# A change to a kernel

A Trainium2 kernel in raw Bass. Each change is traced through the code before it is run; then its result is given, and at the end why.

## The inputs

From the reference program:

~~~python
kernel_name = 'mk_flamingo_gated_d2_seqx_r4_7be636'
~~~

The reference program's inputs, by name, type and shape:

~~~text
x: float32 [16, 112, 256]
ctx_1024: float32 [16, 375, 256]
mask_BxS2_ik0: int32 [16, 375]
g_xattn: float32 [2]
g_ffn: float32 [2]
L0_xattn_ln_t_g: float32 [256]
L0_xattn_ln_t_b: float32 [256]
L0_xattn_ln_a_g: float32 [256]
L0_xattn_ln_a_b: float32 [256]
L0_xattn_Wq: float32 [256, 256]
L0_xattn_bq: float32 [256]
L0_xattn_Wk: float32 [256, 256]
L0_xattn_bk: float32 [256]
L0_xattn_Wv: float32 [256, 256]
L0_xattn_bv: float32 [256]
L0_xattn_ln_p_g: float32 [256]
L0_xattn_ln_p_b: float32 [256]
L0_ffn_router_DE: float32 [256, 8]
L0_ffn_w1_eDF: float32 [8, 256, 704]
L0_ffn_w3_eDF: float32 [8, 256, 704]
L0_ffn_w2_eFD: float32 [8, 704, 256]
L0_ffn_ws1_DF: float32 [256, 704]
L0_ffn_ws3_DF: float32 [256, 704]
L0_ffn_ws2_FD: float32 [704, 256]
L1_xattn_w1_w: float32 [256, 256]
L1_xattn_w1_b: float32 [256]
L1_xattn_w2_w: float32 [256, 512]
L1_xattn_w2_b: float32 [256]
L1_ffn_Wr: float32 [256, 8]
L1_ffn_rb: float32 [8]
L1_ffn_W1: float32 [8, 256, 512]
L1_ffn_W2: float32 [8, 512, 256]
L1_ffn_W3: float32 [8, 256, 512]
L1_ffn_Ws1: float32 [256, 512]
L1_ffn_Ws2: float32 [512, 256]
L1_ffn_Ws3: float32 [256, 512]
~~~

## The kernel

This version passes the check below. Parts that the changes do not touch are left out, as marked.

~~~python
from contextlib import ExitStack
import concourse.bass as bass
from concourse import mybir
F32 = mybir.dt.float32
I32 = mybir.dt.int32
ACT = mybir.ActivationFunctionType
ALU = mybir.AluOpType
AX_X = mybir.AxisListType.X
P = 128
NB, T, S, D = 16, 112, 375, 256
KD = D // P
SJ = 3
# ... lines 13 to 19 left out
E = 8
# ... lines 21 to 23 left out
GT = 4
GN = GT * T
FIRST, LAST = -4, NB + 5
VECTORS, SMALL = 6, 11
class Layer:
    def __init__(self, n, F, K):
        self.n, self.F, self.K = n, F, K
        self.FC = -(-F // P)
        self.tiles = NB * T * K // P + E - 1
        self.halves = -(-F // 512)
        self.FH = F // self.halves
        self.early = NB // GT - n
        self.loop_hi = 4 + (self.tiles - 4) // 4 * 4
    def half(self, c):
        return self.rows(c) <= P // 2
    def rows(self, c):
        return min(P, self.F - c * P)
LAYERS = (Layer(0, 704, 1), Layer(1, 512, 2))
# ... lines 42 to 44 left out
    def take(self, *shape):
        n = 1
        for s in shape:
            n *= s
        for part in self.parts:
            t, a, b = part
            if a + n <= b:
                part[1] = a + n
                v = t[:, a:a + n]
                if len(shape) == 2:
                    v = v.rearrange("p (a b) -> p a b", a=shape[0])
                if len(shape) == 3:
                    v = v.rearrange("p (a b c) -> p a b c", a=shape[0], b=shape[1])
                if len(shape) == 4:
                    v = v.rearrange("p (a b c d) -> p a b c d", a=shape[0], b=shape[1], c=shape[2])
                return v
        raise ValueError("arena is full")
class Count:
    def __init__(self, sem, start=0):
        self.sem, self.start = sem, start
    def at(self, value):
        return value + self.start if self.start else value
class Steps:
    def __init__(self, count):
        self.sem, self.n, self.base = count.sem if count else None, 0, 0
    def one(self):
        self.n += 1
        return 1
    def total(self):
# ... lines 74 to 79 stand in the diff
    return not isinstance(value, int) or value > 0
def upto(value, most):
# ... lines 82 to 84 left out
def tile_of(t, b):
    return t[0:T, bass.ds(b, 1), :].rearrange("p a d -> p (a d)")
def flamingo(nc, x, ctx, mask, g_xattn, g_ffn, ln_t_g, ln_t_b, ln_a_g, ln_a_b, Wq, bq, Wk, bk, Wv, bv, ln_p_g,
# ... lines 88 to 93 left out
    with stack:
        def sb(name, cols, dt=F32):
# ... lines 96 to 101 left out
        xn_rows = [nc.dram_tensor(f"xn_rows{l.n}", [NB, T, D], F32, kind="Internal").ap() for l in LAYERS]
        WCOLS = LAYERS[0].F * 4 * E + LAYERS[0].FC * D * E
        W = sb("expert_weights", WCOLS)
        xs_t = sb("x_stream", NB * D)
        xnT_t = sb("xn_turned", KD * NB * T)
        R = sb("work", 7936)
# ... lines 108 to 110 left out
        ps = stack.enter_context(nc.psum_tensor("ps", [P, 8, 512], F32))
        xs = xs_t[:, :].rearrange("p (b d) -> p b d", b=NB)
        xnT = xnT_t[:, :].rearrange("p (k n) -> p k n", k=KD)
        def expert_views(l):
            n13 = E * 4 * l.F
            gu = W[:, 0:n13].rearrange("p (e m k f) -> p e m k f", e=E, m=2, k=KD)
            back = W[:, n13:n13 + E * l.FC * D].rearrange("p (e c d) -> p e c d", e=E, c=l.FC)
# ... lines 118 to 123 left out
        ident = f.take(P)
        ones = f.take(P)
        before = f.take(T)
# ... lines 127 to 148 left out
        def one_layer(kind, name, l):
            return Count(sem(f"{kind}{l.n}_{name}"))
# ... lines 151 to 154 left out
        A, B = [], []
        for l in LAYERS:
# ... lines 157 to 239 left out
            if l.n == 0:
                m.midT_s = Arena((R, 0, 2688)).take(l.FC, GN)
                sar = Arena((R, 3072, 5888))
# ... lines 243 to 254 left out
            sar = Arena(*spare[0]) if l.n == 0 else Arena((R, 0, 7936), (W, used1, used1 + 4096))
            m.ohc = sar.take(NB * l.K, P)
            m.tab = sar.take(NB * l.K, (2 - l.n) * l.tiles)
            m.oht = m.tab[:, :, 0:l.tiles] if l.n == 0 else sar.take(NB * l.K, l.tiles)
            early = m.ohc.rearrange("p n c -> p (n c)")
            (m.sel, m.eq, m.oh0, m.oh1, m.both, m.acc, m.acc2, m.tot, m.rank) = (
                early[:, j * NB * E:(j + 1) * NB * E].rearrange("p (b e) -> p b e", e=E) for j in range(9))
            m.mx = sar.take(NB)
            m.lk, m.lw = sar.take(2, NB), sar.take(2, NB)
            m.rev = sar.take(E)
            m.thr = sar.take(14)
            m.cmp = sar.take(E, 14)
# ... lines 267 to 272 stand in the diff
            m.pad_i = sar.take(l.tiles).bitcast(I32)
            m.colf = sar.take(P)
            m.tcmp = sar.take(l.tiles, E)
            m.dest = sar.take(NB * l.K)
            m.rev_i, m.thr_i, m.tile_i, m.dest_i = (sar.take(n).bitcast(I32) for n in (E, 14, l.tiles, NB * l.K))
# ... lines 278 to 294 left out
            m.iota_done = one_layer("f", "iota_done", l)
            m.up_copied = one_layer("f", "up_copied", l)
            m.disp_sel = one_layer("f", "disp_sel", l)
            m.ranks_read = one_layer("f", "ranks_read", l)
# ... lines 299 to 301 left out
            m.gate_ready = one_layer("f", "gate_ready", l)
            m.own_dve = one_layer("f", "own_dve", l)
# ... lines 304 to 309 stand in the diff
                m.midT_d = one_layer("f", "midT_d", l)
            else:
# ... lines 312 to 317 left out
            m.gate_done = both_layers("f_gate_done", l, NB // GT * l0.FC)
# ... lines 319 to 352 left out
        def load_expert(eng, l, e4, s):
# ... lines 354 to 356 left out
            back = W[:, E * 4 * l.F:E * (4 * l.F + l.FC * D)]
            for m_, w in ((0, g_w), (1, u_w)):
                src = w.rearrange("e d f -> (e d) f")[bass.ds(e4 * (D // 4), D), :].rearrange("(k p) f -> p k f", p=P)
                eng.dma_start(gu[:, bass.ds(e4 + 2 * m_, 2)], src).then_inc(s.sem, 16)
            full = l.F // P
            rows = b_w.rearrange("e f d -> (e f) d")
# ... lines 363 to 369 left out
        DMAS = [3 + (l.F % P > 0) for l in LAYERS]
        def attention_left(eng, l):
            a = A[l.n]
            eng.wait_ge(a.final_read.sem, a.final_read.at(NB))
            eng.wait_ge(a.logits_ready.sem, a.logits_ready.at(NB))
            eng.wait_ge(a.xnT_ready.sem, a.xnT_ready.at(NB))
# ... lines 376 to 386 left out
        def load_shared(eng, l):
# ... lines 388 to 391 left out
            for k_, w in ((0, g_w), (1, u_w)):
                rows = w.rearrange("(k p) f -> p k f", p=P)
# ... lines 394 to 407 left out
        def _(sp):
# ... lines 409 to 411 left out
            def ctx_load(l, b):
# ... lines 413 to 423 left out
                rows = ctx[b].rearrange("(p j) d -> p (j d)", j=SJ)
# ... lines 425 to 501 left out
            def back(j, u):
                if due(j - 3):
                    sp.wait_ge(m.fin_ready.sem, m.fin_ready.at(j - 3))
                src = yg[1][0:2 * NB * T, :].rearrange("(k n) d -> n k d", k=2)[bass.ds(j * T, T)]
                sp.dma_start(m.fin[0:T, u], src).then_inc(fin_in[u].sem, 16)
# ... lines 507 to 519 left out
        def _(act):
# ... lines 521 to 552 left out
            def attention(l):
                a = A[l.n]
                def body(i, u):
# ... lines 556 to 624 left out
                    if has(b):
                        act.wait_ge(a.router_done.sem, a.router_done.at(b + 1))
                        nc.scalar.activation(tile_of(logits, b), ps[0:T, 3, 264:264 + E], ACT.Copy,
                                             scale=1.0 if l.n == 0 else SCALE).then_inc(a.logits_ready.sem, 1)
# ... lines 629 to 641 left out
            def first_chunk(l, c):
                m = B[l.n]
                r = l.rows(c)
                act.wait_ge(m.gate_done.sem, m.gate_done.at(c + 1))
                if c > 1:
                    act.wait_ge(m.mid_ready.sem, m.mid_ready.at(c - 1))
                nc.scalar.activation(m.silu_s[c % 2][0:r], ps[0:r, 0, 0:GN], ACT.Silu).then_inc(m.silu_ready.sem, 1)
                if l.half(c):
                    up = ps[r:2 * r, 0, 0:GN]
                else:
                    act.wait_ge(m.up_done.sem, m.up_done.at(c + 1))
                    up = ps[0:r, 1, 0:GN]
                nc.scalar.copy(m.midT_s[0:r, c], up).then_inc(m.up_copied.sem, 1)
            def gates(l):
                m = B[l.n]
                act.wait_ge(m.lk_ready.sem, m.lk_ready.at(1))
                nc.scalar.activation(token_w[0:T].rearrange("p b k -> p k b")[:, 0:l.K], m.lw[0:T, 0:l.K], ACT.Sigmoid
                                     ).then_inc(m.gate_ready.sem, 1)
            def shared(l, late=False):
                a, m = A[l.n], B[l.n]
                def group(g):
                    for c in range(l.FC):
                        n = g * l.FC + c
                        r = l.rows(c)
                        act.wait_ge(m.gate_done.sem, m.gate_done.at(n + 1))
                        if due(n - 1):
                            act.wait_ge(m.mid_ready.sem, m.mid_ready.at(n - 1))
                        nc.scalar.activation(m.silu_s[c % 2][0:r], ps[0:r, c % 2, 0:GN], ACT.Silu
                                             ).then_inc(m.silu_ready.sem, 1)
                        if g == 1 or late:
                            if l.half(c):
                                up = ps[r:2 * r, c % 2, 0:GN]
                            else:
# ... lines 675 to 687 stand in the diff
                m = B[l.n]
                C1 = 4
# ... lines 690 to 698 stand in the diff
                            if h == 0:
                                if due(i * l.halves):
                                    act.wait_ge(m.rmid_ready.sem, m.rmid_ready.at(i * l.halves))
                            if l.n == 0 and h == 0 and isinstance(i, int) and i == 0:
                                act.wait_ge(m.slots_ready.sem, m.slots_ready.at(1))
# ... lines 704 to 710 stand in the diff
                            act.wait_ge(m.rout_done.sem, m.rout_done.at(i))
                        nc.scalar.copy(m.midT[:, 0:C1], ps[:, 5, :].rearrange("p (c t) -> p c t", c=C1)
                                       ).then_inc(m.midT_a.sem, 1)
                turn(0, 0)
                run_tiles(act, l, body, 0)
            setup(LAYERS[0])
            attention(LAYERS[0])
            shared(LAYERS[0])
            routed(LAYERS[0])
            act.wait_ge(B[0].rout_done.sem, B[0].rout_done.at(LAYERS[0].tiles))
# ... lines 721 to 727 left out
        def _(pe):
            mm = nc.tensor.matmul
# ... lines 730 to 787 left out
            def attention(l):
                a = A[l.n]
                def body(i, u):
# ... lines 791 to 804 left out
                    if isinstance(i, int) and due(upto(i - 5, NB)):
                        pe.wait_ge(a.xnT_ready.sem, a.xnT_ready.at(upto(i - 5, NB)))
# ... lines 807 to 832 left out
                    if has(b):
# ... lines 834 to 840 left out
                        for k in range(KD):
                            ins = mm(ps[0:T, 7, 0:D], a.crossT[:, k], w[:, k], start=(k == 0), stop=(k == KD - 1))
                        ins.then_inc(a.final_done.sem, 1)
                    b, v = i - 1, (u - 1) % 4
                    if has(b):
# ... lines 846 to 848 left out
                        for k in range(KD):
                            for j in range(SJ):
# ... lines 851 to 856 stand in the diff
                    if due(upto(i + 2, NB)):
                        pe.wait_ge(a.q_ready.sem, a.q_ready.at(upto(i + 2, NB)))
                    if isinstance(i, int) and due(upto(b, NB)):
                        pe.wait_ge(a.logits_ready.sem, a.logits_ready.at(upto(b, NB)))
                    if has(b):
                        pe.wait_ge(a.xnT_ready.sem, a.xnT_ready.at(b + 1))
                        for k in range(KD):
                            ins = mm(ps[0:T, 3, 264:264 + E], xnT[:, k, b * T:(b + 1) * T], route_w[l.n][:, k], start=(k == 0),
# ... lines 865 to 898 left out
            def first_chunk(l, c):
                a, m = A[l.n], B[l.n]
                r = l.rows(c)
                if c == 0:
                    pe.wait_ge(m.shared_in.sem, m.shared_in.at(32 + 32 * l.half(l.FC - 1)))
                    pe.wait_ge(a.kT_ready.sem, a.kT_ready.at(NB))
                    pe.wait_ge(a.xnT_ready.sem, a.xnT_ready.at(GT))
                else:
                    pe.wait_ge(m.silu_ready.sem, m.silu_ready.at(c))
                    pe.wait_ge(m.up_copied.sem, m.up_copied.at(c))
# ... lines 909 to 911 left out
                for half, done in ((0, m.gate_done), (1, m.up_done)):
# ... lines 913 to 915 left out
                    ins.then_inc(done.sem, 1)
            def both(l, g, c, bank):
                m = B[l.n]
                r = l.rows(c)
                for k in range(KD):
                    ins = mm(ps[0:2 * r, bank, 0:GN], m.ws_mix[:, k], xnT[:, k, g * GN:(g + 1) * GN],
                             start=(k == 0), stop=(k == KD - 1))
                ins.then_inc(m.gate_done.sem, 1)
            def ranks(l):
# ... lines 925 to 1012 stand in the diff
                        u = u % 4
                        pe.wait_ge(g_in[u].sem, g_in[u].at(16 * (i // 4 + 1)
# ... lines 1015 to 1024 stand in the diff
                        pe.wait_ge(m.gT_ready.sem, m.gT_ready.at(i + 1))
                        for half, free, done in ((0, m.rsilu_ready, m.rgate_done), (1, m.rmid_ready, m.rup_done)):
                            for h in range(l.halves):
# ... lines 1028 to 1040 stand in the diff
                            if due(i):
                                pe.wait_ge(m.midT_d.sem, m.midT_d.at(i))
                        if due(i - 1):
                            pe.wait_ge(m.y_ready.sem, m.y_ready.at(i - 1))
                        for c in range(l.FC):
                            r = l.rows(c)
                            w = wback[l.n][0:r, bass.ds(e, 1), c, :].rearrange("p a d -> p (a d)")
                            ins = mm(ps[:, 7, 0:D], m.midT[0:r, c], w, start=(c == 0), stop=(c == l.FC - 1))
                        ins.then_inc(m.rout_done.sem, 1)
                    if has(i, l.tiles):
                        pe.wait_ge(m.rmid_ready.sem, m.rmid_ready.at((i + 1) * l.halves))
                        if due(i):
# ... lines 1053 to 1069 stand in the diff
            v_.memset(mv, 1.0).then_inc(init_dve, 1)
            v_.memset(uvar, 1.0).then_inc(init_dve, 1)
            def masks(a):
# ... lines 1073 to 1076 left out
            def weights_before(a):
# ... lines 1078 to 1080 left out
                v_.tensor_tensor(bq_c, bq_c, ps[:, 4, 0:2], ALU.add).then_inc(bias_own, 1)
                v_.tensor_tensor(bk_c, bk_c, ps[:, 4, 2:4], ALU.add).then_inc(bias_own, 1)
# ... lines 1083 to 1099 left out
            def attention(l):
# ... lines 1101 to 1104 left out
                def body(i, u):
# ... lines 1106 to 1112 left out
                    def newton(n):
# ... lines 1114 to 1121 left out
                        else:
                            v_.scalar_tensor_tensor(rstd[:, w1, :] if n == 5 else guess, newt, ROOT[n // 3][1], guess,
                                                    ALU.add, ALU.mult).then_inc(chain.sem, chain.one())
                    newton(0)
                    b, v = i, u
                    if has(b):
# ... lines 1128 to 1130 left out
                        else:
# ... lines 1132 to 1137 left out
                            v_.tensor_tensor_reduce(a.probs[0:T], ps[0:T, 4, 0:S], a.mask_add[0:T, v % 2],
                                                    1.0, -BIG, ALU.add, ALU.max, smax[0:T]).then_inc(own.sem, own.one())
# ... lines 1140 to 1191 left out
                    if has(b) and l.n == 0:
# ... lines 1193 to 1196 left out
                        v_.scalar_tensor_tensor(tile_of(xs, b), a.cross[0:T, w1], rstd[0:T, w1, 3:4], tile_of(xs, b),
                                                ALU.mult, ALU.add).then_inc(a.x_done.sem, 1)
# ... lines 1199 to 1226 left out
                    if l.n == 0:
                        v_.tensor_scalar(uvar[:, 0:5], mv[:, w, 0:5, 1], EPS, None, ALU.add
                                         ).then_inc(own.sem, own.one())
                        v_.tensor_scalar(uvar[:, 5:6], mv[:, w, 5:6, 1], 1.0 + EPS, EPS * EPS, ALU.mult,
                                         ALU.add).then_inc(own.sem, own.one())
                    else:
                        v_.tensor_scalar(uvar, mv[:, w, :, 1], EPS, None, ALU.add).then_inc(own.sem, own.one())
                    dve.wait_ge(own.sem, own.total())
                    v_.tensor_scalar(guess.bitcast(I32), uvar.bitcast(I32), -0.5, float(0x5f1ffff9), ALU.mult,
                                     ALU.add).then_inc(chain.sem, chain.one())
                def final(b, v):
                    dve.wait_ge(a.final_done.sem, a.final_done.at(b + 1))
                    dve.wait_ge(own.sem, own.total())
                    if l.n == 0:
                        if due(b - 1):
                            dve.wait_ge(a.x_done.sem, a.x_done.at(b - 1))
                        v_.scalar_tensor_tensor(a.cross[0:T, v % 2], ps[0:T, 7, 0:D], rinv[0:T, v:v + 1],
                                                a.vbias[0:T], ALU.mult, ALU.add).then_inc(a.final_read.sem, 1)
                    else:
# ... lines 1246 to 1249 left out
                        v_.scalar_tensor_tensor(tile_of(xs, b), ps[0:T, 7, 0:D], rinv[0:T, v:v + 1],
                                                tile_of(xs, b), ALU.mult, ALU.add).then_inc(a.final_read.sem, 1)
                def tail(i, u):
                    b = i + 2
                    if l.n == 1 and has(b):
                        dve.wait_ge(a.xpart_done.sem, a.xpart_done.at(b + 1))
                        dve.wait_ge(a.xb_ready.sem, a.xb_ready.at(b + 1))
                        v_.scalar_tensor_tensor(tile_of(xs, b), ps[0:T, 7, D:2 * D], tanh_a, tile_of(xs, b), ALU.mult,
                                                ALU.add).then_inc(a.xpart_read.sem, 1)
                loop(body)
            def results(l, g):
# ... lines 1261 to 1274 stand in the diff
                def over_e(v):
# ... lines 1276 to 1282 stand in the diff
                for k in range(l.K):
                    oh = (m.oh0, m.oh1)[k]
                    v_.tensor_reduce(m.mx[0:T], m.sel[0:T], AX_X, ALU.max).then_inc(own.sem, own.one())
# ... lines 1286 to 1291 stand in the diff
                    v_.tensor_reduce(m.mx[0:T], m.eq[0:T], AX_X, ALU.max).then_inc(own.sem, own.one())
                    dve.wait_ge(own.sem, own.total())
                    v_.tensor_tensor(oh[0:T], m.eq[0:T], over_e(m.mx[0:T]), ALU.is_equal).then_inc(own.sem, own.one())
                    dve.wait_ge(own.sem, own.total())
                    if k + 1 < l.K:
                        v_.scalar_tensor_tensor(be(m.sel), be(oh), -BIG, be(m.sel), ALU.mult, ALU.add
# ... lines 1298 to 1300 left out
                    v_.tensor_reduce(m.lk[0:T, k], m.acc[0:T], AX_X, ALU.add).then_inc(own.sem, own.one())
                    dve.wait_ge(own.sem, own.total())
                if l.K == 1:
                    v_.tensor_copy(m.both[0:T], m.oh0[0:T]).then_inc(m.disp_sel.sem, 1)
                    v_.tensor_copy(m.lw[0:T, 0], m.lk[0:T, 0]).then_inc(m.lk_ready.sem, 1)
                else:
                    v_.tensor_tensor(m.both[0:T], m.oh0[0:T], m.oh1[0:T], ALU.add).then_inc(m.disp_sel.sem, 1)
# ... lines 1308 to 1313 left out
                v_.tensor_copy(m.colf[0:T], m.col_i[0:T]).then_inc(own.sem, own.one())
                dve.wait_ge(m.disp_pe.sem, m.disp_pe.at(1))
# ... lines 1316 to 1322 stand in the diff
                dve.wait_ge(own.sem, own.total())
                src, dst = m.acc, m.acc2
                d = 1
                while d < NB:
                    v_.tensor_copy(dst[0:T, 0:d], src[0:T, 0:d]).then_inc(own.sem, own.one())
                    v_.tensor_tensor(dst[0:T, d:NB], src[0:T, d:NB], src[0:T, 0:NB - d], ALU.add
# ... lines 1329 to 1337 left out
                v_.tensor_reduce(m.ntile[0:T], m.cmp[0:T], AX_X, ALU.add).then_inc(own.sem, own.one())
# ... lines 1339 to 1343 left out
                while d < E:
                    v_.tensor_copy(c2[0:T, 0:d], c1[0:T, 0:d]).then_inc(own.sem, own.one())
                    v_.tensor_tensor(c2[0:T, d:E], c1[0:T, d:E], c1[0:T, 0:E - d], ALU.add).then_inc(own.sem, own.one())
# ... lines 1347 to 1355 left out
                v_.tensor_tensor(src[0:T], dst[0:T], m.rank[0:T], ALU.add).then_inc(own.sem, own.one())
                dve.wait_ge(own.sem, own.total())
                v_.tensor_tensor(dst[0:T], src[0:T], over_b(c2[0:T]), ALU.add).then_inc(own.sem, own.one())
# ... lines 1359 to 1370 left out
                v_.tensor_reduce(m.texp[0:T], m.tcmp[0:T], AX_X, ALU.add).then_inc(own.sem, own.one())
# ... lines 1372 to 1379 left out
                v_.tensor_scalar(m.padz[0:T], m.tile_no[0:T], 1.0, float(P), ALU.add, ALU.mult).then_inc(own.sem, own.one())
# ... lines 1381 to 1384 left out
                v_.tensor_reduce(m.tlf[0:T], m.oht[0:T], AX_X, ALU.add).then_inc(own.sem, own.one())
# ... lines 1386 to 1394 left out
                if l.n == 0:
                    dve.wait_ge(m.gate_ready.sem, m.gate_ready.at(1))
                    gates = token_w[0:T, :, 0:1].to_broadcast([T, n, l.tiles])
                    v_.tensor_tensor(m.tab[0:T, :, l.tiles:2 * l.tiles], m.oht[0:T], gates, ALU.mult
                                     ).then_inc(own.sem, own.one())
                    dve.wait_ge(own.sem, own.total())
# ... lines 1401 to 1417 stand in the diff
                if l.n == 1:
                    v_.tensor_scalar(m.second, m.slotf, float(NB * T), -float(NB * T), ALU.is_ge, ALU.mult
                                     ).then_inc(own.sem, own.one())
# ... lines 1421 to 1452 stand in the diff
                    if has(i, l.tiles):
                        u = u % 4
# ... lines 1455 to 1460 left out
                        v_.tensor_copy(m.yo[:, u % 2], ps[:, 7, 0:D]).then_inc(m.y_ready.sem, 1)
                def body(i, u):
                    if has(i, l.tiles):
                        for h in range(l.halves):
                            dve.wait_ge(m.rsilu_ready.sem, m.rsilu_ready.at(i * l.halves + h + 1))
                            dve.wait_ge(m.rup_done.sem, m.rup_done.at(i * l.halves + h + 1))
# ... lines 1467 to 1470 left out
                            if l.n == 0:
                                v_.scalar_tensor_tensor(mid, ps[:, 2 + h, 0:l.FH], m.gslot[:, bass.ds(i, 1)], silu,
# ... lines 1473 to 1478 stand in the diff
                        if due(i):
                            dve.wait_ge(m.rout_done.sem, m.rout_done.at(i))
                        v_.tensor_copy(m.midT[:, 4], ps[:, 6, 0:P])
                        r = l.rows(5)
                        v_.tensor_copy(m.midT[0:r, 5], ps[0:r, 6, P:2 * P]).then_inc(m.midT_d.sem, 1)
                run_tiles(dve, l, body, 0)
            masks(A[0])
            attention(LAYERS[0])
# ... lines 1487 to 1499 left out
            def add(j, u):
# ... lines 1501 to 1503 left out
                v_.scalar_tensor_tensor(xt, m.fin[0:T, u, 0], tw[:, 0:1], xt, ALU.mult, ALU.add
                                   ).then_inc(own.sem, own.one())
                dve.wait_ge(own.sem, own.total())
                v_.scalar_tensor_tensor(xt, m.fin[0:T, u, 1], tw[:, 1:2], xt, ALU.mult, ALU.add
                                        ).then_inc(m.fin_ready.sem, 1)
            n = own.n
            with dve.Fori(0, GT * l.early - 3, 4) as r:
                own.base = r
# ... lines 1512 to 1518 stand in the diff
        @block.gpsimd
        def _(pool):
            g_ = nc.gpsimd
            g_.memset(ident, 0.0).then_inc(ident_ready, 1)
            g_.memset(ones, 1.0).then_inc(ident_ready, 1)
            pool.wait_ge(ident_ready, 2)
            g_.affine_select(out=ident, in_=ident, compare_op=ALU.not_equal, fill=1.0, base=0, pattern=[[-1, P]],
# ... lines 1526 to 1555 left out
            def middle(l, g, c, copied):
                m = B[l.n]
                r = l.rows(c)
                pool.wait_ge(m.silu_ready.sem, m.silu_ready.at(g * l.FC + c + 1))
                pool.wait_ge(m.up_copied.sem, m.up_copied.at(copied + c + 1))
                g_.tensor_tensor(m.midT_s[0:r, c], m.silu_s[c % 2][0:r], m.midT_s[0:r, c], ALU.mult
                                 ).then_inc(m.mid_ready.sem, 1)
            def dispatch(l):
                a, m = A[l.n], B[l.n]
                attention_left(pool, l)
                g_.iota(m.rev_i, pattern=[[-1, E]], base=E, channel_multiplier=0).then_inc(m.iota_done.sem, 1)
                g_.iota(m.thr_i, pattern=[[P, 14]], base=0, channel_multiplier=0).then_inc(m.iota_done.sem, 1)
                g_.iota(m.tile_i, pattern=[[1, l.tiles]], base=0, channel_multiplier=0).then_inc(m.iota_done.sem, 1)
                g_.iota(m.dest_i, pattern=[[T, NB], [NB * T, l.K]], base=1, channel_multiplier=1
                        ).then_inc(m.iota_done.sem, 1)
                g_.iota(m.pad_i, pattern=[[P, l.tiles]], base=NB * T * l.K + 1, channel_multiplier=1
                        ).then_inc(m.iota_done.sem, 1)
                g_.iota(m.col_i, pattern=[[1, P]], base=0, channel_multiplier=0).then_inc(m.iota_done.sem, 1)
# ... lines 1574 to 1576 left out
            def routed(l):
# ... lines 1578 to 1580 left out
                rows = xn_rows[l.n].rearrange("b t d -> (b t) d")
# ... lines 1582 to 1638 left out
~~~

## The check

Each version is built for the chip and then run in the instruction-level simulator with its race detector on. The run must end, and the outputs must be finite and agree with the reference within bounds. A version can fail by a data race, a semaphore race, a deadlock, NaN or inf, wrong values, a read of memory that it has not written, or a refusal by the build. The simulator fills memory that was never written with NaN and refuses most reads of bytes that still belong to an earlier tile.

## Change 1, to the kernel above

~~~diff
--- before.py
+++ after.py
@@ -74,6 +74,11 @@
         return self.n if isinstance(self.base, int) else self.base + self.n
 def kv_slot(l, b):
     return b % 4 if l.n == 0 else (4, 6, 7, 5, 0, 1, 2, 3)[b % KV1]
+def read_order(l):
+    return (1, 2, 0, 3) if l.n == 0 else (1, 0, 2, 3)
+def table_bank(part):
+    c = (part + 1) // 2
+    return (c + 1) % 2 + (0 if part % 2 else 2)
 def ups(l, g, c):
     return g * (l.FC - l.half(l.FC - 1)) + c + 1
 def due(value):
@@ -267,6 +272,7 @@
             m.ntile, m.cum, m.cum2 = sar.take(E), sar.take(E), sar.take(E)
             m.posf = sar.take(NB * l.K)
             m.tlf, m.pmf = sar.take(NB * l.K), sar.take(NB * l.K)
+            m.found = sar.take((2 - l.n) * l.tiles)
             m.slotf, m.second = sar.take(l.tiles), sar.take(l.tiles)
             m.tile_no, m.texp = sar.take(l.tiles), sar.take(l.tiles)
             m.padf, m.padz = sar.take(l.tiles), sar.take(l.tiles)
@@ -304,6 +310,7 @@
             m.tab_ready = one_layer("f", "tab_ready", l)
             m.tab_done = one_layer("f", "tab_done", l)
             m.tab_read = one_layer("f", "tab_read", l)
+            m.dest_done = one_layer("f", "dest_done", l)
             m.slots_ready = one_layer("f", "slots_ready", l)
             if l.n == 0:
                 m.late_in = one_layer("f", "late_in", l)
@@ -675,13 +682,14 @@
                                 act.wait_ge(m.up_done.sem, m.up_done.at(ups(l, g, c)))
                                 up = ps[0:r, 2 + c % 2, 0:GN]
                             nc.scalar.copy(m.midT_s[0:r, c], up).then_inc(m.up_copied.sem, 1)
+                        if g == 1 and c == 0:
+                            gates(l)
                 if late:
                     act.wait_ge(m.shared_done.sem, m.shared_done.at(l.early))
                     group(NB // GT - 1)
                     return
                 act.wait_ge(a.cross_done.sem, a.cross_done.at(NB))
                 act.wait_ge(a.final_done.sem, a.final_done.at(NB))
-                gates(l)
                 for g in range(1, l.early):
                     group(g)
             def routed(l):
@@ -690,9 +698,11 @@
                 def turn(i, u):
                     if has(i, l.tiles):
                         act.wait_ge(m.gturn_done.sem, m.gturn_done.at(i + 1))
-                        nc.scalar.copy(m.gT[:, u % 2], ps[:, 4, 0:KD * P].rearrange("p (k t) -> p k t", k=KD)
+                        nc.scalar.copy(m.gT[:, u % 2], ps[:, 2 if i < 2 else 4, 0:KD * P].rearrange("p (k t) -> p k t", k=KD)
                                        ).then_inc(m.gT_ready.sem, 1)
                 def body(i, u):
+                    if i == 0:
+                        turn(1, 1)
                     if has(i, l.tiles):
                         for h in range(l.halves):
                             act.wait_ge(m.rgate_done.sem, m.rgate_done.at(i * l.halves + h + 1))
@@ -704,7 +714,8 @@
                             scale = m.gslot[:, bass.ds(i, 1)] if l.n == 0 else 1.0
                             nc.scalar.activation(m.silu[:, h * l.FH:(h + 1) * l.FH], ps[:, h, 0:l.FH], ACT.Silu, scale=scale
                                                  ).then_inc(m.rsilu_ready.sem, 1)
-                    turn(i + 1, u + 1)
+                    if i > 0:
+                        turn(i + 1, u + 1)
                     if has(i, l.tiles):
                         act.wait_ge(m.mturn_done.sem, m.mturn_done.at(i + 1))
                         if due(i):
@@ -851,6 +862,8 @@
                                 ins = mm(ps[:, 6, k * T:(k + 1) * T], a.kv[0:SR, kv_slot(l, b), j, k * P:(k + 1) * P],
                                          a.pT[0:SR, j], start=(j == 0), stop=(j == SJ - 1))
                         ins.then_inc(a.cross_done.sem, 1)
+                    if i >= NB + 3:
+                        back(l, 0, i - NB - 3)
                     if 0 <= i - DRAIN < l.FC:
                         first_chunk(l, i - DRAIN)
                     b = i - 5
@@ -925,88 +938,101 @@
                 m = B[l.n]
                 pe.wait_ge(m.disp_sel.sem, m.disp_sel.at(1))
                 sel = m.both[0:T].rearrange("p b e -> p (b e)")
-                mm(ps[0:T, 2, 0:NB * E], before[0:T], sel, start=True, stop=True)
+                mm(ps[0:T, 1, 0:NB * E], before[0:T], sel, start=True, stop=True)
                 mm(ps[0:T, 3, 0:NB * E], ones[0:T, 0:T], sel, start=True, stop=True).then_inc(m.disp_pe.sem, 1)
-            def table(l):
+            def table(l, part):
                 m = B[l.n]
-                pe.wait_ge(m.tab_ready.sem, m.tab_ready.at(1))
-                n, cols = NB * l.K, (2 - l.n) * l.tiles
-                for j in range(n):
-                    ins = mm(ps[:, 2, 0:cols], m.ohc[0:T, j], m.tab[0:T, j], start=(j == 0), stop=(j == n - 1))
+                cols, n = (2 - l.n) * l.tiles, 2 * l.FC + (part + 1) // 2
+                if part == 0:
+                    pe.wait_ge(m.tab_ready.sem, m.tab_ready.at(1))
+                if part % 2:
+                    pe.wait_ge(m.silu_ready.sem, m.silu_ready.at(n))
+                else:
+                    pe.wait_ge(m.mid_ready.sem, m.mid_ready.at(n))
+                first = part * NB // 2
+                for j in range(first, first + NB // 2):
+                    ins = mm(ps[:, table_bank(part), 0:cols], m.ohc[0:T, j], m.tab[0:T, j], start=(j == first),
+                             stop=(j == first + NB // 2 - 1))
                 ins.then_inc(m.tab_done.sem, 1)
-            def shared(l, late=False):
+            def back(l, g, c):
                 a, m = A[l.n], B[l.n]
-                if late:
-                    pe.wait_ge(m.rsilu_ready.sem, m.rsilu_ready.at(l.tiles * l.halves))
-                    pe.wait_ge(m.rmid_ready.sem, m.rmid_ready.at(l.tiles * l.halves))
-                    pe.wait_ge(m.gT_ready.sem, m.gT_ready.at(l.tiles))
-                    pe.wait_ge(m.midT_a.sem, m.midT_a.at(l.tiles))
-                    pe.wait_ge(m.y_ready.sem, m.y_ready.at(l.tiles))
-                else:
-                    pe.wait_ge(a.logits_ready.sem, a.logits_ready.at(NB))
+                if c == 0 and g == 0:
                     pe.wait_ge(a.crossT_ready.sem, a.crossT_ready.at(NB))
                     pe.wait_ge(a.final_read.sem, a.final_read.at(NB))
                     pe.wait_ge(m.back_in.sem, m.back_in.at(16 * (DMAS[l.n] - 2)))
-                    pe.wait_ge(a.xnT_ready.sem, a.xnT_ready.at(NB))
-                def back(g, c):
-                    pe.wait_ge(m.mid_ready.sem, m.mid_ready.at(g * l.FC + c + 1))
-                    if c == 0 and g:
-                        pe.wait_ge(m.shared_read.sem, m.shared_read.at(g * GT))
-                    r = l.rows(c)
-                    for j in range(GT):
-                        ins = mm(ps[0:T, 4 + j, 0:D], m.midT_s[0:r, c, j * T:(j + 1) * T], m.ws_back[0:r, c],
-                                 start=(c == 0), stop=(c == l.FC - 1))
-                    if c == l.FC - 1:
-                        ins.then_inc(m.shared_done.sem, 1)
-                def group(g):
+                if c == 0 and g:
+                    pe.wait_ge(m.shared_read.sem, m.shared_read.at(GT * g))
+                pe.wait_ge(m.mid_ready.sem, m.mid_ready.at(g * l.FC + c + 1))
+                r = l.rows(c)
+                for j in range(GT):
+                    ins = mm(ps[0:T, 4 + j, 0:D], m.midT_s[0:r, c, j * T:(j + 1) * T], m.ws_back[0:r, c],
+                             start=(c == 0), stop=(c == l.FC - 1))
+                if c == l.FC - 1:
+                    ins.then_inc(m.shared_done.sem, 1)
+            def chunk(l, g, c):
+                m = B[l.n]
+                n = g * l.FC + c
+                r = l.rows(c)
+                if l.half(c):
+                    pe.wait_ge(m.silu_ready.sem, m.silu_ready.at(n - 1))
+                    pe.wait_ge(m.mid_ready.sem, m.mid_ready.at(n - 1))
+                    both(l, g, c, c % 2)
+                    return
+                for half, bank, free, done in ((0, c % 2, m.silu_ready, m.gate_done),
+                                               (1, 2 + c % 2, m.mid_ready, m.up_done)):
+                    pe.wait_ge(free.sem, free.at(n - 1))
+                    if c == 1 and l.half(l.FC - 1):
+                        pe.wait_ge(m.mid_ready.sem, m.mid_ready.at(n - 1))
+                    if g == 1 and c == 0:
+                        pe.wait_ge(m.silu_ready.sem, m.silu_ready.at(n))
+                        pe.wait_ge(m.up_copied.sem, m.up_copied.at(n))
+                    if g == 1 and c == 1:
+                        pe.wait_ge(m.ranks_read.sem, m.ranks_read.at(2))
+                    part = 2 * c - 3 if half == 0 else 2 * c - 2
+                    if g == 2 and 0 <= part < 2 * l.K:
+                        pe.wait_ge(m.tab_read.sem, m.tab_read.at(part + 1))
+                    pe.nop(nofuse=True)
+                    for k in range(KD):
+                        ins = mm(ps[0:r, bank, 0:GN], m.ws_gu[:, half, k, c * P:c * P + r],
+                                 xnT[:, k, bass.ds(g * GN, GN)], start=(k == 0), stop=(k == KD - 1))
+                    ins.then_inc(done.sem, 1)
+            def shared(l):
+                a, m = A[l.n], B[l.n]
+                for c in range(2, l.FC - 1):
+                    back(l, 0, c)
+                pe.wait_ge(a.logits_ready.sem, a.logits_ready.at(NB))
+                pe.wait_ge(a.xnT_ready.sem, a.xnT_ready.at(NB))
+                last = (0, l.FC - 1)
+                for g in range(1, l.early):
                     for c in range(l.FC):
-                        n = g * l.FC + c
-                        r = l.rows(c)
-                        if l.half(c):
-                            pe.wait_ge(m.silu_ready.sem, m.silu_ready.at(n - 1))
-                            pe.wait_ge(m.mid_ready.sem, m.mid_ready.at(n - 1))
-                            both(l, g, c, c % 2)
-                            back(g, c - 1)
-                            continue
-                        for half, up_bank, free, done in ((0, c % 2, m.silu_ready, m.gate_done),
-                                                          (1, 2 + c % 2, m.mid_ready, m.up_done)):
-                            if due(n - 1):
-                                pe.wait_ge(free.sem, free.at(n - 1))
-                            if c == 1 and l.half(l.FC - 1):
-                                pe.wait_ge(m.mid_ready.sem, m.mid_ready.at(n - 1))
-                            if g == 2 and c == 0 and half == 1:
-                                pe.wait_ge(m.tab_read.sem, m.tab_read.at(1))
-                            if g == 1 and c == 0:
-                                pe.wait_ge(m.silu_ready.sem, m.silu_ready.at(n))
-                                pe.wait_ge(m.up_copied.sem, m.up_copied.at(n))
-                                if half:
-                                    pe.wait_ge(m.ranks_read.sem, m.ranks_read.at(2))
-                            pe.nop(nofuse=True)
-                            for k in range(KD):
-                                ins = mm(ps[0:r, up_bank, 0:GN], m.ws_gu[:, half, k, c * P:c * P + r],
-                                         xnT[:, k, bass.ds(g * GN, GN)], start=(k == 0), stop=(k == KD - 1))
-                            ins.then_inc(done.sem, 1)
-                        if c:
-                            back(g, c - 1)
-                    back(g, l.FC - 1)
-                if not late:
-                    for c in range(l.FC):
-                        back(0, c)
-                        if c == 2:
+                        chunk(l, g, c)
+                        if (g, c) == (1, 0):
                             ranks(l)
-                    for g in range(1, l.early):
-                        group(g)
-                        if g == 1:
-                            table(l)
-                else:
-                    group(NB // GT - 1)
+                        if (g, c) == (l.early - 1, l.FC - 1):
+                            return
+                        if g == 2 and 0 <= 2 * c - 1 < 2 * l.K:
+                            table(l, 2 * c - 1)
+                        back(l, *last)
+                        if g == 2 and 2 * c < 2 * l.K:
+                            table(l, 2 * c)
+                        last = (g, c)
+            def shared_late(l):
+                a, m = A[l.n], B[l.n]
+                pe.wait_ge(m.rsilu_ready.sem, m.rsilu_ready.at(l.tiles * l.halves))
+                pe.wait_ge(m.rmid_ready.sem, m.rmid_ready.at(l.tiles * l.halves))
+                pe.wait_ge(m.gT_ready.sem, m.gT_ready.at(l.tiles))
+                pe.wait_ge(m.midT_a.sem, m.midT_a.at(l.tiles))
+                pe.wait_ge(m.y_ready.sem, m.y_ready.at(l.tiles))
+                g = NB // GT - 1
+                for c in range(l.FC):
+                    chunk(l, g, c)
+                    if c:
+                        back(l, g, c - 1)
+                back(l, g, l.FC - 1)
             def routed(l):
                 m = B[l.n]
                 g_in = (m.g_in0, m.g_in1, m.g_in2, m.g_in3)
-                pe.wait_ge(m.weights_in.sem, m.weights_in.at(16 * DMAS[l.n] * (E - 1 + l.n)))
-                if l.n == 0:
-                    pe.wait_ge(m.late_in.sem, m.late_in.at(16 * DMAS[0]))
-                pe.wait_ge(m.shared_read.sem, m.shared_read.at(GT * l.early))
+                g = l.early - 1
                 C1 = 4
                 def turn(i, u):
                     if has(i, l.tiles):
@@ -1015,10 +1041,13 @@
                                                       if isinstance(i, int) else 4 * (i - u) + 16))
                         if due(i):
                             pe.wait_ge(m.gT_ready.sem, m.gT_ready.at(i))
+                        bank = 2 if i < 2 else 4
                         for k in range(KD):
-                            ins = nc.tensor.transpose(ps[:, 4, k * P:(k + 1) * P], m.g[u][:, k * P:(k + 1) * P], ident)
+                            ins = nc.tensor.transpose(ps[:, bank, k * P:(k + 1) * P], m.g[u][:, k * P:(k + 1) * P], ident)
                         ins.then_inc(m.gturn_done.sem, 1)
                 def body(i, u):
+                    if i == 1:
+                        pe.wait_ge(m.shared_read.sem, m.shared_read.at(GT * g + 1 + read_order(l).index(0)))
                     turn(i + 1, u + 1)
                     if has(i, l.tiles):
                         e = pe.value_load(tile_expert[0:1, bass.ds(i, 1)], min_val=0, max_val=E - 1)
@@ -1028,13 +1057,23 @@
                                 if h == 0:
                                     if due(i * l.halves):
                                         pe.wait_ge(free.sem, free.at(i * l.halves))
+                                    else:
+                                        last_free = (m.silu_ready, m.mid_ready)[half]
+                                        pe.wait_ge(last_free.sem, last_free.at(l.early * l.FC))
+                                        pe.wait_ge(m.gT_ready.sem, m.gT_ready.at(1 + half))
+                                if i == 0 and h == 1:
+                                    pe.wait_ge(m.mid_ready.sem, m.mid_ready.at(l.early * l.FC))
                                 for k in range(KD):
                                     w = wgu[l.n][:, bass.ds(e, 1), half, k, h * l.FH:(h + 1) * l.FH]
                                     ins = mm(ps[:, 2 * half + h, 0:l.FH], m.gT[:, u % 2, k],
                                              w.rearrange("p a f -> p (a f)"), start=(k == 0), stop=(k == KD - 1))
                                 ins.then_inc(done.sem, 1)
+                    if i == 0:
+                        back(l, g, l.FC - 1)
                     if has(i - 1, l.tiles):
                         e = pe.value_load(tile_expert[0:1, bass.ds(i - 1, 1)], min_val=0, max_val=E - 1)
+                        if i == 1:
+                            pe.wait_ge(m.shared_read.sem, m.shared_read.at(GT * l.early))
                         if due(i):
                             pe.wait_ge(m.midT_a.sem, m.midT_a.at(i))
                         if l.FC > C1:
@@ -1053,17 +1092,25 @@
                             pe.wait_ge(m.midT_a.sem, m.midT_a.at(i))
                         for c in range(l.FC):
                             r = l.rows(c)
+                            if i == 0 and c % C1 == 0:
+                                j = read_order(l).index(1 + c // C1)
+                                pe.wait_ge(m.shared_read.sem, m.shared_read.at(GT * g + 1 + j))
                             ins = nc.tensor.transpose(ps[0:r, 5 + c // C1, (c % C1) * P:(c % C1 + 1) * P],
                                                       m.mid[:, c * P:c * P + r], ident)
                         ins.then_inc(m.mturn_done.sem, 1)
+                pe.wait_ge(m.mid_ready.sem, m.mid_ready.at(l.early * l.FC - 1))
                 turn(0, 0)
+                back(l, g, l.FC - 2)
+                pe.wait_ge(m.weights_in.sem, m.weights_in.at(16 * DMAS[l.n] * (E - 1 + l.n)))
+                if l.n == 0:
+                    pe.wait_ge(m.late_in.sem, m.late_in.at(16 * DMAS[0]))
                 run_tiles(pe, l, body, 0)
             for l in LAYERS:
                 setup(l)
                 attention(l)
                 shared(l)
                 routed(l)
-            shared(LAYERS[1], late=True)
+            shared_late(LAYERS[1])
         @block.vector
         def _(dve):
             v_ = nc.vector
@@ -1261,14 +1308,13 @@
                 m = B[l.n]
                 tanh_f = tanh_g[0:T, 2 + l.n:3 + l.n]
                 dve.wait_ge(m.shared_done.sem, m.shared_done.at(g + 1))
-                for j in range(GT):
+                for j in (read_order(l) if g == l.early - 1 else range(GT)):
                     xt = tile_of(xs, g * GT + j)
                     v_.scalar_tensor_tensor(xt, ps[0:T, 4 + j, 0:D], tanh_f, xt, ALU.mult, ALU.add
                                             ).then_inc(m.shared_read.sem, 1)
             def dispatch(l):
                 a, m = A[l.n], B[l.n]
                 own = Steps(m.own_dve)
-                dve.wait_ge(m.iota_done.sem, m.iota_done.at(6))
                 attention_left(dve, l)
                 def be(v):
                     return v[0:T].rearrange("p b e -> p (b e)")
@@ -1276,7 +1322,6 @@
                     return v.unsqueeze(2).to_broadcast([T, NB, E])
                 def over_b(v):
                     return v.unsqueeze(1).to_broadcast([T, NB, E])
-                v_.tensor_copy(m.rev[0:T], m.rev_i[0:T]).then_inc(own.sem, own.one())
                 (v_.tensor_tensor(m.sel[0:T], logits[0:T], over_b(rb_bc[0:T]), ALU.add) if l.n else
                 v_.tensor_copy(m.sel[0:T], logits[0:T])).then_inc(own.sem, own.one())
                 dve.wait_ge(own.sem, own.total())
@@ -1286,6 +1331,9 @@
                     dve.wait_ge(own.sem, own.total())
                     v_.tensor_tensor(m.eq[0:T], m.sel[0:T], over_e(m.mx[0:T]), ALU.is_equal
                                        ).then_inc(own.sem, own.one())
+                    if k == 0:
+                        dve.wait_ge(m.iota_done.sem, m.iota_done.at(6))
+                        v_.tensor_copy(m.rev[0:T], m.rev_i[0:T]).then_inc(own.sem, own.one())
                     dve.wait_ge(own.sem, own.total())
                     v_.tensor_tensor(m.eq[0:T], m.eq[0:T], over_b(m.rev[0:T]), ALU.mult).then_inc(own.sem, own.one())
                     dve.wait_ge(own.sem, own.total())
@@ -1316,7 +1364,7 @@
                 tot = m.tot[0:T]
                 v_.tensor_copy(tot, ps[0:T, 3, 0:NB * E].rearrange("p (b e) -> p b e", b=NB)
                                ).then_inc(m.ranks_read.sem, 1)
-                v_.tensor_copy(m.rank[0:T], ps[0:T, 2, 0:NB * E].rearrange("p (b e) -> p b e", b=NB)
+                v_.tensor_copy(m.rank[0:T], ps[0:T, 1, 0:NB * E].rearrange("p (b e) -> p b e", b=NB)
                                ).then_inc(m.ranks_read.sem, 1)
                 dve.wait_ge(m.ranks_read.sem, m.ranks_read.at(2))
                 v_.tensor_copy(m.acc[0:T], tot).then_inc(own.sem, own.one())
@@ -1401,17 +1449,28 @@
                 v_.tensor_tensor(m.tab[0:T, :, 0:l.tiles], m.oht[0:T], per_slot(m.dest[0:T], l.tiles), ALU.mult
                                  ).then_inc(m.tab_ready.sem, 1)
                 m.dve_steps = own.n
+            def found_part(l, part):
+                m = B[l.n]
+                found = ps[:, table_bank(part), 0:(2 - l.n) * l.tiles]
+                dve.wait_ge(m.tab_done.sem, m.tab_done.at(part + 1))
+                if part == 0:
+                    v_.tensor_copy(m.found, found).then_inc(m.tab_read.sem, 1)
+                else:
+                    dve.wait_ge(m.tab_read.sem, m.tab_read.at(part))
+                    dve.nop(nofuse=True)
+                    v_.tensor_tensor(m.found, m.found, found, ALU.add).then_inc(m.tab_read.sem, 1)
             def slots(l):
                 m = B[l.n]
                 own = Steps(m.own_dve)
                 own.n = m.dve_steps
-                dve.wait_ge(m.tab_done.sem, m.tab_done.at(1))
-                found = ps[:, 2, 0:l.tiles]
+                dve.wait_ge(m.tab_read.sem, m.tab_read.at(2 * l.K))
+                dve.nop(nofuse=True)
+                found = m.found[:, 0:l.tiles]
                 v_.scalar_tensor_tensor(m.padz, found, 0.0, m.padf, ALU.is_equal, ALU.mult).then_inc(own.sem, own.one())
                 if l.n == 0:
                     v_.tensor_scalar(slot_token[:, 0:l.tiles], found, -1.0, 0.0, ALU.add, ALU.max
                                      ).then_inc(own.sem, own.one())
-                    v_.tensor_copy(m.gslot, ps[:, 2, l.tiles:2 * l.tiles]).then_inc(own.sem, own.one())
+                    v_.tensor_copy(m.gslot, m.found[:, l.tiles:2 * l.tiles]).then_inc(own.sem, own.one())
                 else:
                     v_.tensor_scalar(m.slotf, found, -1.0, 0.0, ALU.add, ALU.max).then_inc(own.sem, own.one())
                 dve.wait_ge(own.sem, own.total())
@@ -1421,32 +1480,31 @@
                     dve.wait_ge(own.sem, own.total())
                     v_.tensor_tensor(slot_token[:, 0:l.tiles], m.slotf, m.second, ALU.add).then_inc(own.sem, own.one())
                 v_.scalar_tensor_tensor(slot_dest[:, 0:l.tiles], found, -1.0, m.padz, ALU.add, ALU.add
-                                        ).then_inc(m.tab_read.sem, 1)
-                dve.wait_ge(own.sem, own.total())
-                dve.wait_ge(m.tab_read.sem, m.tab_read.at(1))
+                                        ).then_inc(m.dest_done.sem, 1)
+                dve.wait_ge(own.sem, own.total())
+                dve.wait_ge(m.dest_done.sem, m.dest_done.at(1))
                 dve.nop(nofuse=True).then_inc(m.slots_ready.sem, 1)
-            def shared(l, late=False):
+            def shared(l):
                 m = B[l.n]
-                def middles(g):
+                def middle(g, c):
+                    n = g * l.FC + c
+                    r = l.rows(c)
+                    dve.wait_ge(m.silu_ready.sem, m.silu_ready.at(n + 1))
+                    if not l.half(c):
+                        dve.wait_ge(m.up_done.sem, m.up_done.at(ups(l, g, c)))
+                    up = ps[r:2 * r, c % 2, 0:GN] if l.half(c) else ps[0:r, 2 + c % 2, 0:GN]
+                    v_.tensor_tensor(m.midT_s[0:r, c], m.silu_s[c % 2][0:r], up, ALU.mult
+                                     ).then_inc(m.mid_ready.sem, 1)
+                for g in range(2, l.early):
                     for c in range(l.FC):
-                        n = g * l.FC + c
-                        r = l.rows(c)
-                        dve.wait_ge(m.silu_ready.sem, m.silu_ready.at(n + 1))
-                        if not l.half(c):
-                            dve.wait_ge(m.up_done.sem, m.up_done.at(ups(l, g, c)))
+                        middle(g, c)
                         if c == 0:
-                            dve.wait_ge(m.shared_done.sem, m.shared_done.at(g))
-                        up = ps[r:2 * r, c % 2, 0:GN] if l.half(c) else ps[0:r, 2 + c % 2, 0:GN]
-                        v_.tensor_tensor(m.midT_s[0:r, c], m.silu_s[c % 2][0:r], up, ALU.mult
-                                         ).then_inc(m.mid_ready.sem, 1)
-                if late:
-                    results(l, NB // GT - 1)
-                    return
-                slots(l)
-                results(l, 1)
-                for g in range(2, l.early):
-                    middles(g)
-                    results(l, g)
+                            results(l, g - 1)
+                        for part in (2 * c - 1, 2 * c):
+                            if g == 2 and 0 <= part < 2 * l.K:
+                                found_part(l, part)
+                                if part == 2 * l.K - 1:
+                                    slots(l)
             def routed(l):
                 m = B[l.n]
                 def out(i, u):
@@ -1473,6 +1531,8 @@
                                                         ALU.mult, ALU.mult).then_inc(m.rmid_ready.sem, 1)
                             else:
                                 v_.tensor_tensor(mid, silu, ps[:, 2 + h, 0:l.FH], ALU.mult).then_inc(m.rmid_ready.sem, 1)
+                    if i == 0:
+                        results(l, l.early - 1)
                     out(i - 1, u - 1)
                     if has(i, l.tiles) and l.FC > 4:
                         dve.wait_ge(m.mturn_done.sem, m.mturn_done.at(i + 1))
@@ -1512,7 +1572,7 @@
                 for u in range(4):
                     add(r + u, u)
             own.base, own.n = 0, n + GT * l.early
-            shared(l, late=True)
+            results(l, NB // GT - 1)
             dve.wait_ge(m.shared_read.sem, m.shared_read.at(NB))
             for j in range(GT * l.early, NB):
                 add(j, j % 4)
~~~

### Trace

1. Hunks in order.
 - Helpers: `read_order` and `table_bank`. Parts 0, 1, 2, 3 map to PSUM banks 3, 0, 2, 1.
 - Arena: `m.found` takes 42 columns (layer 0) or 35 (layer 1). Semaphore `dest_done` is new.
 - ACT shared: `gates(l)` moves behind chunk (1,0).
 - ACT routed: turn reads bank 2 for i < 2, and turn(1,1) moves to the head of body(0).
 - PE attention: `back(l, 0, 0)` and `back(l, 0, 1)` run at i = 19, 20, on banks 4-7.
 - PE: `ranks` uses banks 1 and 3. `table` is split into 2K parts. `back`, `chunk`, `shared` and `shared_late` are rewritten, so from chunk (1,0) on each back in `shared` is one chunk behind.
 - PE routed: the last two backs of the last early group are woven in, with new waits on `shared_read`, `silu_ready`, `mid_ready` and `gT_ready`.
 - DVE: `results` gets an order, `iota_done` and the `rev` copy move, and rank is read from bank 1. `found_part` is new, and `slots` reads SBUF. `shared` loses `dve.wait_ge(m.shared_done.sem, m.shared_done.at(g))` at c == 0, and `results` runs after the next group's first middle.

2. Constants. Layer 0: FC = 6, halves = 2, early = 4, tiles = 21, and chunk 5 has 64 rows (half). Layer 1: FC = 4, halves = 1, early = 3, tiles = 35, no half chunk.

3. Ranks. PE order is chunk(1,0), which writes banks 0 and 2, then ranks in banks 1 and 3. chunk(1,0) waits `silu_ready.at(n)` and `up_copied.at(n)` with n = FC, so first_chunk's banks 0 and 1 have been read. Bank 3 held the logits, and `logits_ready.at(NB)` is waited on before. chunk(1,1) waits `ranks_read.at(2)` before banks 1 and 3 are reused. This holds.

4. `gates` behind (1,0). ACT waits `lk_ready`, which DVE posts beside `disp_sel`. For K = 1 nothing printed before it needs ACT's group-1 work. K = 2's line is left out. No cycle shows.

5. `rev`. The iota wait and copy come before the DVE `own` wait and the multiply that reads `m.rev`. The second k reads it already written.

6. Table parts.
 - Part 0 (bank 3) waits mid_ready 2·FC, part 1 (bank 0) silu_ready 2·FC+1, part 2 (bank 2) mid_ready 2·FC+1, and part 3 (bank 1) silu_ready 2·FC+2. Those counts cover the last readers of the banks, provided the counts mean what they say.
 - Reuse: chunk(2,1) up waits tab_read 1, chunk(2,2) gate waits 2 and up waits 3 (K = 2), and chunk(2,3) gate waits 4. These match the banks.
 - DVE: middle(2,0), results(1), found 0, middle(2,1), found 1 and, for K = 2, found 2, then middle(2,2) and found 3. PE issues table 0 after back(1,FC-1), so shared_done 2 comes first. No deadlock.
 - Each accumulation is its own start/stop group in one bank. `found_part` adds one PSUM and one SBUF operand on VectorE, which is legal, and each later add waits on the tab_read before it.

7. The removed `shared_done.at(g)` wait. It protected two things. First, midT_s: can DVE's middle(2,0) overwrite column block 0 while back(1,0) reads it? DVE waits up_done of chunk(2,0), which PE issues after back(1,0) through back(1,FC-2). The Trainium skill's TensorE page says that matmuls start and complete in program order. The overwrite is safe, and likewise c = FC-1, whose chunk follows back(1,FC-1).

8. Second, the writers of `mid_ready`. Groups 0 and 1 are incremented by Pool (`g_.tensor_tensor(...).then_inc(m.mid_ready.sem, 1)`), and the early groups from 2 by DVE (`for g in range(2, l.early)`). Is Pool's last increment ordered before DVE's first? Layer 0, numbers:
 - Pool's middle n = 11 makes mid_ready 12. It waits silu_ready 12 and up_copied 12.
 - ACT copies up for n = 11, then at n = 12 waits gate_done 13 and `mid_ready.at(n - 1)` = 11, and posts silu_ready 13. Value 11 comes from Pool's n = 10.
 - PE's chunk(2,0) has n = 12: silu_ready 11, then mid_ready 11. The back before it, back(1,4), waits mid_ready 11. back(1,5), which waits 12, is now issued after chunk(2,0).
 - DVE's middle(2,0) waits silu_ready 13 and up_done for the chunk, then increments mid_ready.
 None of these needs Pool's n = 11 to be complete.

9. Could another wait close it? DVE's earlier printed waits are attention_left, iota_done, disp_pe, ranks_read and gate_ready; none follows Pool's n = 11. `results(l, 1)`, with shared_done 2, now runs after middle(2,0), too late. `results(l, 0)` would give shared_done 1 only, i.e. mid_ready 6. Some dispatch lines are left out, but a wait there could not easily refer to group 1's last product. ACT's program order gives up_copied 12 before silu 12, which only lets Pool start.

10. Consequence. Pool n = 11 and DVE n = 12 are concurrent. PE's `mid_ready.at(12)` in back(1,5) can be met by DVE's increment with Pool's still pending. The matmul could then read midT_s block 5 while Pool writes it. ACT's wait of 12 before the silu_s[1] rewrite has the same ambiguity, as does table(0). In layer 1 the same happens at Pool's n = 7, DVE's n = 8 and a wait of 8. Pool's 448-column two-input op probably ends before ACT's silu followed by DVE's multiply, so values may still come out right, but no wait imposes it.

11. Routed start. turn(0) in bank 2 waits mid_ready 23 (layer 0, last bank-2 use n = 22) or 11 (layer 1, n = 10). turn(1) waits gT_ready 1. Up matmuls in bank 2 wait gT_ready 2, and ACT performs turn(1,1) first. Layer 0's gate half h = 1 waits mid_ready 24 for bank 1's half chunk. Bank 4's first turn waits for tile 0's read: 3rd in layer 0, 2nd in layer 1. Banks 5 and 6 have per-bank waits, and bank 7 waits for all. These close.

12. Early backs at i = 19, 20 wait crossT_ready 16 and final_read 16. The printed later PE work is logits in bank 3 and first chunks in 0/1. Lines 807 to 832 are left out. `i < 2` on a loop register depends on run_tiles and value comparison, which are not shown; no verdict rests on it. Arena room for `found` cannot be formed.

13. Weighing: bank rotation and slot waits are consistent. The one open fault is the handover of `mid_ready` from Pool to DVE at 2·FC, unordered once the `shared_done` wait is gone and `results` is later. It is structural on every run and met first in layer 0. The forecast is that the race detector reports a semaphore race on `mid_ready`; a data race on midT_s is its secondary form.

Verdict before the run: it fails with a semaphore race (chance of passing: 22 in 100).

### Result

The version failed with a semaphore race.

~~~text
SemaphoreRace: DVE (I-11639) increments semaphore 163:f_mid_ready from 12 to 13 and is not ordered after PE (I-2959)'s wait for it >= 12, which can be met by Pool (I-13612) (incremented it to 12) and also by this update: on hardware the wait may pass after either.
~~~

## Trying a fix

Steps 8 to 10 found this fault: Pool's `middle` for n = 11 raises `f_mid_ready` to 12, DVE's for n = 12 to 13, and PE's wait for 12 can count either. DVE must wait for Pool's 12, which keeps `results` late.

~~~diff
--- before.py
+++ after.py
@@ -1493,4 +1493,6 @@
                     if not l.half(c):
                         dve.wait_ge(m.up_done.sem, m.up_done.at(ups(l, g, c)))
+                    if g == 2 and c == 0:
+                        dve.wait_ge(m.mid_ready.sem, m.mid_ready.at(n))
                     up = ps[r:2 * r, c % 2, 0:GN] if l.half(c) else ps[0:r, 2 + c % 2, 0:GN]
                     v_.tensor_tensor(m.midT_s[0:r, c], m.silu_s[c % 2][0:r], up, ALU.mult
~~~

DVE's first increment now follows all 2·FC increments by Pool, 12 in layer 0 and 8 in layer 1, so waits for those counts have one meaning. Pool's last product needs only chunk (1, FC-1) and ACT's copy, neither of which waits for DVE's group 2, so no cycle arises. The late group already follows `shared_done`. The remaining risk is a hidden race in the routed start, where left-out buffers could overlap `midT_s` or the weights. Chance of passing: 70 in 100.

The patched version passed the check.

The run confirms that DVE's wait for `mid_ready` at 12 (8 in layer 1) closes the race without a deadlock; the patched version was not run on a chip. The patch cures the fault and keeps `results` late. It gives up only the overlap of DVE's first group 2 product with Pool's last. DVE need not wait on `mid_ready` itself: waiting for `shared_done` 2, posted after PE's wait for 12, would order it behind Pool's 12 as well.

## Why change 1 failed

An increment that a wait for at least a count did not count is safe when it is ordered after the wait, or after the increments that the wait counted. The message applies this rule.

Before the change both held: DVE ran `results(l, 1)`, with its `shared_done` wait, ahead of group 2, and waited again at `shared_done.at(g)`. PE posts that after `back(1, FC-1)`.

By the code a chip is exposed too: PE could read `midT_s` block 5 before Pool finishes it.

The trace in hindsight. The forecast of the trace was right. Step 8 decided it, and step 9 ruled out the later `results(l, 1)`. Step 7's "It protected two things" credits the removed wait with too much: before the change `slots(l)` had already waited for `tab_done` and `results(l, 1)` for `shared_done` 2 ahead of group 2, so the order was lost only because `slots` and `results` both moved behind the first middle as well. Step 8's producers for groups 0 and 1 rested on Pool calls that are left out, and the message confirms Pool's increment to 12. Step 9 partly guessed about left-out dispatch lines; the result settles that none orders the pair in layer 0. Step 10's "probably ends before" is a timing guess that the results leave open. Step 12 rested on left-out lines; the patched version passed, which settles the build and simulator doubts about arena room and `i < 2`. The layer 1 handover at 8 is guarded by the same added line.

To carry over. When a counting semaphore passes from one incrementing engine to another and a change delays or removes a wait at that seam, check that the new engine's first increment is ordered after the old engine's last or after the wait for that value. A wait for one less than the handover value orders it after neither.
